# A change to a kernel

A Trainium2 kernel in raw Bass. Each change is traced through the code before it is run; then its result is given, and at the end why.

## The inputs

From the reference program:

~~~python
kernel_name = 'mk_decoder_postln_d1_seqx_r4_542f23'
~~~

The reference program's inputs, by name, type and shape:

~~~text
x: float32 [8, 512, 256]
ctx_1024: float32 [8, 512, 256]
L0_attn_Wqkv: float32 [256, 768]
L0_attn_Wout: float32 [256, 256]
L0_xattn_w_q: float32 [256, 256]
L0_xattn_b_q: float32 [256]
L0_xattn_w_k: float32 [256, 256]
L0_xattn_b_k: float32 [256]
L0_xattn_w_v: float32 [256, 256]
L0_xattn_b_v: float32 [256]
L0_xattn_w_o: float32 [256, 256]
L0_xattn_b_o: float32 [256]
L0_ffn_gate_w: float32 [8, 256]
L0_ffn_we_gate: float32 [8, 256, 256]
L0_ffn_we_up: float32 [8, 256, 256]
L0_ffn_we_down: float32 [8, 256, 256]
L0_ffn_ws_gate: float32 [512, 256]
L0_ffn_ws_up: float32 [512, 256]
L0_ffn_ws_down: float32 [256, 512]
~~~

## The kernel

This version passes the check below. Parts that the changes do not touch are left out, as marked.

~~~python
import concourse.bass as bass
from concourse import mybir
from contextlib import ExitStack
from dataclasses import dataclass, field
import numpy as np
F32 = mybir.dt.float32
F32R = mybir.dt.float32r
ALU = mybir.AluOpType
ACT = mybir.ActivationFunctionType
AX = mybir.AxisListType
P = 128
B, T, D = 8, 512, 256
H, HD = 16, 16
TT = T // P
FC = D // P
HG = 4
NG = H // HG
HM = H // FC
NSC, RING = 3, 4
# ... lines 20 to 25 left out
NMAX = H * TT
# ... lines 27 to 29 left out
HI, LO = 0, 1
# ... lines 31 to 33 left out
FIRST, SECOND = 0, 1
SELF, CROSS = 0, 1
LAG = 2
TASKS = {
# ... lines 38 to 74 left out
C6 = {
    0: [("ck", 0, 7)], 1: [("nm1", 1, 6), ("ot1", 0, 5)], 2: [("ot1", 1, 5), ("cq", 1, 7)],
    3: [("ot1", 2, 5), ("ck", 1, 7)], 4: [("ot1", 3, 5), ("cv", 0, 7)], 5: [("nm1", 2, 6), ("cv", 1, 7)], 7: [("nt1", 0, 5)],
    8: [("nt1", 1, 5)], 9: [("nm1", 3, 6), ("w1", 0, 5)], 10: [("w1", 1, 5)], 11: [("ln1", 0, 5)], 12: [("ln1", 1, 5)],
# ... lines 79 to 88 stand in the diff
       "ot0": TT, "ot1": TT, "nm0": NG, "nm1": NG, "x": 1, "c": 1}
SPLIT = ("q", "k", "ck", "cq", "xt", "nt0", "nt1", "nm0", "nm1", "x", "c")
# ... lines 91 to 95 left out
class Half:
# ... lines 97 to 132 left out
    def owners(self):
# ... lines 134 to 138 left out
    def base(self):
# ... lines 140 to 147 left out
    return kind in PER and kind not in ("x", "c")
def job_at(kind):
    return NM_AT if kind in ("nm0", "nm1") else JOB_AT
# ... lines 151 to 157 left out
        before = (CROSS, b - 3) if exists(b - 3) else (SELF, b - 1)
    else:
        before = (SELF, b + LAG) if exists(b + LAG) else (CROSS, b - 1)
# ... lines 161 to 167 left out
def first(k, before=None):
# ... lines 169 to 172 left out
def second(k, before=None):
# ... lines 174 to 181 left out
    own.table = {**own.table, 11: [("x", 0, 1)], 15: [("q", 0, 1)]}
# ... lines 183 to 192 left out
def behind_loop():
    s7, c4, c5, c6, c7 = (SELF, B - 1), (CROSS, B - 4), (CROSS, B - 3), (CROSS, B - 2), (CROSS, B - 1)
    seventh = first(B - 1, second(B - 2))
    seventh.table = {**seventh.table, **shifted(S7, B - 1)}
# ... lines 197 to 203 left out
    post = Half("post", shifted(TASKS[FIRST], B + 2), last, None, None, c7, c6, c7, result={14: B - 1})
    return [seventh, fifth, sixth, last, post]
def upto(kind, b, n):
    return b * PER[kind] + n + 1
def upto_x1b(b):
    return b * (TT + 1) + TT
def wait_alone(eng, s, value, met, least):
    value = value if isinstance(value, int) else eng.snap(eng.to_reg(value))
# ... lines 212 to 219 stand in the diff
        def sem(name):
            return ctx.enter_context(nc.semaphore(name))
        stage = sb("stage", [P, FC, SLOTS, T], F32R)
        nf = sb("nf", [P, 2, FC, T], F32R)
# ... lines 224 to 227 left out
        xg = sb("xg", [P, 2, FC, T], F32R)
        qk = sb("qk", [P, 2, H // 2, T], F32R)
        on = sb("on", [P, TT, D])
        res = sb("res", [P, TT, D])
# ... lines 232 to 238 stand in the diff
        xin = sb("xin", [P, TT, D])
        rot = res[:, :, :].rearrange("p (a u) d -> p a (u d)", a=2)
# ... lines 241 to 252 left out
        mhalf = sb("mhalf", [P, TT, 1])
        eps = sb("eps", [P, TT, 1])
# ... lines 255 to 262 stand in the diff
        consts_dma = sem("consts_dma")
        in_sem = {n: sem(f"{n}_in") for n in ("x", "c", "xin")}
        job_done = {k: sem(f"{k}_done") for k in PER if k not in ("x", "c")}
        read = {k: sem(f"{k}_read") for k in job_done}
        hi_done = {k: sem(f"{k}_hi") for k in SPLIT}
        lo_done = {k: sem(f"{k}_lo") if k in ("q", "k", "x", "c") else read[k] for k in SPLIT}
        sin_done = {k: sem(f"{k}_sin") for k in ("q", "k")}
        roped = {k: sem(f"{k}_roped") for k in ("q", "k")}
        self_out = [sem(f"self_out{m}") for m in range(FC)]
        cross_out = [sem(f"cross_out{m}") for m in range(FC)]
        stack_in = [[sem(f"stack_in{a}{g}") for g in range(NG)] for a in range(2)]
        smax_done, max_done, st_done, exp_done, pv_done, oev_done = (
# ... lines 275 to 288 left out
        def bank(slot):
            return ps_ring[:, slot, :]
        def is_ahead(b):
            return isinstance(b, int) and b >= B
# ... lines 293 to 308 left out
        def _(sp):
# ... lines 310 to 324 left out
            def stack(inst, before, g):
# ... lines 326 to 328 left out
                if before:
                    free = before[1] * NMAX + 4 * TT * (g + 1)
                    free = free if isinstance(free, int) else sp.snap(sp.to_reg(free))
# ... lines 332 to 346 left out
            shares = slots_x.rearrange("g p t d -> (g p t) d").rearrange("(k p a) d -> k p a d", k=B, p=P)
            def load_ahead(n):
                if n == 0:
                    sp.wait_ge(lo_done["c"], upto("c", B - 1, 0))
# ... lines 351 to 356 stand in the diff
                        sp.wait_ge(x2_out, AHEAD * 16)
                    if n == 2:
                        sp.wait_ge(roped["k"], upto("k", B - 1, 1))
                        sp.wait_ge(roped["q"], upto("q", B - 1, 1))
                    if n == 3:
                        sp.wait_ge(x1b_done, upto_x1b(B - 1))
                        sp.wait_ge(job_done["xt"], upto("xt", B - 1, 1))
                    sp.dma_start(rows_ahead(n - 1), x2_rows[n - 1, :, :, :]).then_inc(in_sem["xin"], 16)
# ... lines 365 to 425 left out
        def _(pool):
            nc.gpsimd.memset(ident[:, :], 0.0).then_inc(consts, 1)
            pool.wait_ge(consts, 1)
            nc.gpsimd.affine_select(out=ident[:, :], in_=ident[:, :], compare_op=ALU.not_equal, fill=1.0,
                                    base=0, pattern=[[-1, P]], channel_multiplier=1).then_inc(consts, 1)
# ... lines 431 to 440 left out
            def split_lo(kind, b, n, out, value, high):
                pool.wait_ge(hi_done[kind], upto(kind, b, n))
                nc.gpsimd.tensor_tensor(out, value, high.bitcast(F32), ALU.subtract).then_inc(lo_done[kind], 1)
            def half(h):
                for s in range(STEPS):
# ... lines 446 to 449 left out
                    for kind, n, b in h.table.get(s, []):
# ... lines 451 to 460 left out
                        if kind in ("qf", "kf"):
                            c = 0 if kind == "qf" else 1
# ... lines 463 to 469 stand in the diff
                            split_lo("c", b, 0, cf[:, LO, :, :], raw[:, :, :], cf[:, HI, :, :])
                        if kind in ("w0", "w1"):
# ... lines 472 to 497 left out
        def _(act):
# ... lines 499 to 515 left out
            def split_hi(kind, b, n, out, value, bias=None):
                if kind in job_done and kind not in ("q", "k"):
                    act.wait_ge(job_done[kind], upto(kind, b, n))
                if bias is None:
                    ins = nc.scalar.activation(out, value, ACT.Copy)
                else:
                    ins = nc.scalar.activation(out, value, ACT.Identity, bias=bias)
                ins.then_inc(hi_done[kind], 1)
# ... lines 524 to 541 left out
            def task(kind, n, b, slot):
# ... lines 543 to 550 left out
                if kind in ("v", "cv"):
                    a = SELF if kind == "v" else CROSS
                    room = values_room((a, b))
                    held = b - 2 if isinstance(b, int) and room != 2 and values_room((a, b - 1)) == 2 else b - 1
                    if exists(held) and room != 2:
                        act.wait_ge(pv_done[a], held * STEPS + STEPS)
                    act.wait_ge(job_done[kind], upto(kind, b, n))
                    nc.scalar.activation(va[:, room, 2 * n:2 * n + 2, :, 0:HD],
                                         bank(slot).rearrange("p (t h d) -> p t h d", t=2, h=H),
                                         ACT.Copy).then_inc(read[kind], 1)
                if kind == "x":
                    act.wait_ge(in_sem["x"], b * 16 + 16)
# ... lines 563 to 572 stand in the diff
                    split_hi("c", b, 0, cf[:, HI, :, :], raw[:, :, :])
                if kind in ("ln0", "ln1"):
# ... lines 575 to 608 left out
            def half(h):
                if h.name == "own0":
                    act.wait_ge(w_ready, 3)
                for s in range(STEPS):
# ... lines 613 to 627 left out
                    for j in range(HG):
# ... lines 629 to 632 left out
                        if h.cur:
                            a, b = h.cur
                            act.wait_ge(st_done[a], b * NMAX + HG * s + j + 1)
# ... lines 636 to 640 left out
                            nc.scalar.activation(prob[:, s % 2, j, :], ps_sc[:, score_bank(h.cur, HG * s + j), :],
                                                 ACT.Exp, scale=HD ** -0.5).then_inc(exp_done[a], 1)
                    if s == 0 and h.tail:
                        head_outputs(h.tail, h.older, NG - 1)
# ... lines 645 to 650 stand in the diff
            def weights_lo(of, at):
                dve.wait_ge(w_hi, at)
                nc.vector.tensor_tensor(w[:, LO, :, of], staged_self[:, :, of], w[:, HI, :, of].bitcast(F32),
                                        ALU.subtract).then_inc(w_ready, 1)
            weights_lo(QK, 2)
            def split_lo(kind, b, n, out, high, value, bias=None):
                dve.wait_ge(hi_done[kind], upto(kind, b, n))
                if bias is None:
                    ins = nc.vector.tensor_tensor(out, value, high.bitcast(F32), ALU.subtract)
                else:
                    ins = nc.vector.scalar_tensor_tensor(out=out, in0=value, scalar=bias, in1=high.bitcast(F32),
                                                         op0=ALU.add, op1=ALU.subtract)
                ins.then_inc(read[kind], 1)
# ... lines 664 to 779 left out
        def _(pe):
# ... lines 781 to 783 left out
            def products(out, pairs):
                parts = [(a, b) for a, b in ((HI, HI), (HI, LO), (LO, HI))]
                for n, (l, r) in enumerate(pairs):
                    for k, (a, b) in enumerate(parts):
                        ins = nc.tensor.matmul(out, l(a), r(b), start=(n == 0 and k == 0),
                                               stop=(n == len(pairs) - 1 and k == len(parts) - 1))
                return ins
            def free(user):
                if user and user[0] == "max":
                    (a, b), n = user[1:]
                    pe.wait_ge(max_done[a], b * NMAX + n + 1)
                elif user:
                    kind, n, b = user
                    pe.wait_ge(read[kind], upto(kind, b, n))
# ... lines 798 to 869 left out
            def head_outputs(inst, before, s):
# ... lines 871 to 875 left out
                if c == 0:
                    if g:
                        pe.wait_ge(oev_done[a], b * NG + g)
                    elif before:
                        pe.wait_ge(oev_done[before[0]], before[1] * NG + NG)
                for j in range(HG):
                    ins = nc.tensor.matmul(ps_out[32 * j:32 * j + 32, :], va[:, values_room(inst), c, HG * g + j, :],
# ... lines 883 to 888 stand in the diff
                if h.name == "own2":
                    pe.wait_ge(consts, 11)
                owners, slots = (h.before.owners() if h.before else [None] * RING), h.slots
# ... lines 892 to 896 left out
                for s in range(STEPS):
                    turn = h.maxima(s)
                    for j in range(HG):
# ... lines 900 to 907 left out
                            inst, n = turn[j]
                            scores_max(inst, n, take(("max", inst, n), ("max", inst[0], n)))
# ... lines 910 to 915 stand in the diff
EXPERTS = list(range(NE, NE + NSHARED)) + list(range(NE))
NX = len(EXPERTS)
I = 256
IC = I // P
CAP = -(-5 * B * T * 2 // (4 * NE))
PLACES = NE * CAP
CH = 256
CT = CH // P
NCH = CAP // CH
# ... lines 925 to 930 left out
SELECTED = 16
CHOSEN = 19
TOKENS = B * T
ROW_W, ROW_N = D, D + NE
# ... lines 935 to 941 stand in the diff
MARGIN = 4
# ... lines 943 to 946 left out
ROOMS = {"we": [3, 2, 3, FC, I], "x2f": [B, 2, FC, T], "weraw": [2, 3, FC, I]}
# ... lines 948 to 977 stand in the diff
        ym = sb("ym", [P, MARGIN, TT, D])
# ... lines 979 to 988 left out
        sel = sb("sel", [P, TT + 1, NE], BF16)
        carry = sb("carry", [P, 1, NE])
        xs = sb("xs", [P, NCH, CT, ROW])
        cw = sb("cw", [P, KEPT, CT, 1])
# ... lines 993 to 999 stand in the diff
            return sums_room[:, n, :, :]
        ps_gu = ctx.enter_context(nc.psum_tensor("ps_gu", [P, 4, T], F32))
        ps_dn = ctx.enter_context(nc.psum_tensor("ps_dn", [P, 2, T], F32))
        ps_t = ctx.enter_context(nc.psum_tensor("ps_t", [P, 2, T], F32))
# ... lines 1004 to 1018 stand in the diff
        xs_in = [sem(f"xs_in{c}") for c in range(NCH)]
        picked = sem("picked")
        added = [sem(f"added{c}") for c in range(NCH)]
        even_in = [sem(f"even_in{s}") for s in range(3)]
        both_done, total_done, moments_done, rstd_done, norm_done = (
            sem("both_done"), sem("total_done"), sem("moments_done"), sem("rstd2d"), sem("norm_done"))
        out_done = sem("out_done")
        TURNS, NJ = (B - AHEAD) * FC, len(JOBS)
# ... lines 1027 to 1031 left out
        def by_pairs(eng, count, body, unit=1):
# ... lines 1033 to 1052 left out
        def out_of_job(j, pair):
            return 2 * j + pair + 1 + (CT * CHUNKS if j >= LATE else 0)
# ... lines 1055 to 1061 stand in the diff
                return None
            n = e + 1 + NSHARED
            par = (j // NCH + 1) % 2
            return n, par, (kk + 1 if par else kk + 2) + 1
        even_rows = sums[0:TOKENS, :].rearrange("(i t p) d -> i p t d", t=TT, p=P)
        odd_rows = x2[0:TOKENS, :].rearrange("(i t p) d -> i p t d", t=TT, p=P)
        @block.sync
        def _(sp):
            def load_block(i):
# ... lines 1071 to 1084 stand in the diff
                    sp.wait_ge(scattered[i % HELD], PER_BLOCK * (i // HELD + 1))
                    if i + HELD == B - 1:
                        sp.wait_ge(x2_out, B * 16)
                    load_block(i + HELD)
                sp.wait_ge(ym_done, out_of_job(i, 1))
                sp.dma_start(even_rows[i], ym[:, i % MARGIN, :, :]).then_inc(sums_out[i % MARGIN], 16)
                if i < 3:
                    sp.wait_ge(w_lo, i + 2)
                    load_weights(i + 3, EXPERTS[i + 3])
            def load_chunk(g, c):
                sp.dma_start(xs[:, c, :, :], slots_x[g]).then_inc(xs_in[c], 16)
            for i in range(B - HELD, B):
                sp.wait_ge(scattered[i % HELD], PER_BLOCK * (i // HELD + 1))
            for g in range(NCH - 1):
                load_chunk(g, g)
            def chunk(kk, j):
# ... lines 1101 to 1112 stand in the diff
                sp.dma_start(total(n), even_rows[JOBS[B + n][0]]).then_inc(even_in[n // 3], 16)
            def load_odd(n):
                sp.dma_start(xin[:, n % HELD, :, 0:D], odd_rows[JOBS[B + n][0]]).then_inc(x_in[n % HELD], 16)
            for c in range(NCH):
                sp.wait_ge(added[c], 16 * CT * (NE - 1))
            sp.wait_ge(dn_done, of_chunk(CHUNKS - NCH - 1))
            for n in range(6):
                load_even(n)
            for c in range(NCH):
                sp.wait_ge(added[c], 16 * CT * NE)
# ... lines 1123 to 1134 left out
                sp.wait_ge(norm_done, TT * (n + 1))
                sp.dma_start(out[JOBS[B + n][0], :, :, :], total(n)).then_inc(out_done, 16)
# ... lines 1137 to 1155 stand in the diff
                if i < AHEAD:
                    pool.wait_ge(x_in[q], 16)
                pool.wait_ge(step_done, (i + 1) * ROUTE_STEPS)
# ... lines 1159 to 1162 left out
                            None, bounds_check=PLACES - 1, oob_is_err=False).then_inc(scattered[q], 16)
            def add(kk, j):
# ... lines 1165 to 1173 stand in the diff
                        ys[:, c, t, :], None, bounds_check=TOKENS + CAP - 1, oob_is_err=True, compute_op=ALU.add) \
                        .then_inc(added[c], 16)
# ... lines 1176 to 1178 left out
            def both(n):
                pool.wait_ge(even_in[n // 3], 16 * (2 if n // 3 == 2 else 3))
                pool.wait_ge(x_in[n % HELD], in_of_odd(n))
                nc.gpsimd.tensor_tensor(total(n), total(n), xin[:, n % HELD, :, 0:D], ALU.add).then_inc(both_done, 1)
            for n in range(2):
                both(n)
            for n in range(B):
# ... lines 1186 to 1196 left out
                pool.wait_ge(rstd_done, 4 * n + 3)
                nc.gpsimd.tensor_tensor(shift[:, q, :, :], shift[:, q, :, :], rstd[:, q, :, :], ALU.mult) \
# ... lines 1199 to 1206 stand in the diff
                                     wraw[:, par, :, :, :].rearrange("p a f i -> p (a f i)"),
                                     ACT.Copy).then_inc(w_hi, 1)
            def x_hi(i, f):
                act.wait_ge(xt_done, (i - AHEAD) * FC + f + 1)
                nc.scalar.activation(xf[:, i, HI, f, :], ps_t[:, 0, :], ACT.Copy).then_inc(xhi_done, 1)
            def table(function, i):
                nc.scalar.activation(warm[:, int(function == ACT.Exp), i:i + 1], eps[:, 0, :], function)
            def scores(i):
                act.wait_ge(shift_done, i + 1)
                nc.scalar.activation(r32[:, 1, :, :], r32[:, 0, :, :], ACT.Exp).then_inc(exp_done, 1)
# ... lines 1217 to 1223 left out
            def h_hi(j, c):
                act.wait_ge(h_done, of_job(j, c))
                if c == 0:
                    if j in (LATE, LATE + 1):
                        act.wait_ge(dn_done, of_chunk(CHUNKS - 2 + j - LATE))
                    elif j >= 2:
                        act.wait_ge(dn_done, of_job(j - 2, 1))
                nc.scalar.activation(hf[:, j % 2, HI, c, :], h[:, c, :], ACT.Copy).then_inc(hhi_done, 1)
            def keep(j):
                for pair in range(2):
# ... lines 1234 to 1236 left out
                    nc.scalar.activation(ym[:, j % MARGIN, 2 * pair:2 * pair + 2, :].rearrange("p t d -> p (t d)"),
                                         ps_dn[:, pair, :], ACT.Copy).then_inc(ym_done, 1)
            def keep_logits(i):
                act.wait_ge(products_done, i + 1)
# ... lines 1241 to 1249 stand in the diff
                if AHEAD <= i + 1 < B:
                    x_hi(i + 1, 0)
# ... lines 1252 to 1261 stand in the diff
                    scores(i + 1)
                    table(ACT.Silu, i + 1)
# ... lines 1264 to 1327 left out
            for n in range(6, B):
                norm(n)
# ... lines 1330 to 1341 stand in the diff
                                        ALU.subtract).then_inc(w_lo, 1)
            def x_lo(i, f):
                dve.wait_ge(xhi_done, (i - AHEAD) * FC + f + 1)
# ... lines 1345 to 1351 stand in the diff
            one, two = (choice[:, c, :, :] for c in range(2))
            number, first_place = (idx[:, c, :, :] for c in range(2))
            def wide(a):
                return a.to_broadcast([P, TT, NE])
            def make_step(i, done):
                def step(ins):
                    done[0] += 1
                    ins.then_inc(step_done, 1)
                    dve.wait_ge(step_done, i * ROUTE_STEPS + done[0])
                return step
            def choose(i):
                done = [0]
                step = make_step(i, done)
# ... lines 1365 to 1378 left out
                step(v.tensor_tensor(eq, rest, wide(top2), ALU.is_equal))
                step(v.tensor_tensor(cand, eq, number, ALU.mult))
                step(v.tensor_reduce(j2, cand, axis=AX.X, op=ALU.min))
# ... lines 1382 to 1387 stand in the diff
                assert done[0] == CHOSEN, done
            def take_counts(i):
                step = make_step(i, [CHOSEN])
                dve.wait_ge(cnt_done, i + 1)
                step(v.tensor_tensor(pos, counts[:, 0:TT, :], carry[:, :, :].to_broadcast([P, TT, NE]), ALU.add))
                v.tensor_tensor(carry[:, :, :], carry[:, :, :], counts[:, TT:TT + 1, :], ALU.add).then_inc(ready, 1)
            def place(i):
                q, done = i % HELD, [CHOSEN + 1]
                step = make_step(i, done)
# ... lines 1397 to 1412 left out
            def product(j, c):
                dve.wait_ge(silu_done, of_job(j, c))
                dve.wait_ge(gu_done, gu_of_job(j, 2 * c + 1))
                if j == LATE:
                    dve.wait_ge(hlo_done, of_chunk(CHUNKS - 2 + c))
                elif j:
                    dve.wait_ge(hlo_done, of_job(j - 1, c))
                nc.vector.tensor_tensor(h[:, c, :], ps_gu[:, 2 * c + 1, :], sg[:, c, :], ALU.mult).then_inc(h_done, 1)
            def h_lo(j, c):
                dve.wait_ge(hhi_done, of_job(j, c))
                nc.vector.tensor_tensor(hf[:, j % 2, LO, c, :], h[:, c, :], hf[:, j % 2, HI, c, :].bitcast(F32),
                                        ALU.subtract).then_inc(hlo_done, 1)
            choose(0)
# ... lines 1426 to 1439 stand in the diff
                    choose(i + 1)
            for j in range(B, LATE):
# ... lines 1442 to 1444 left out
            def pick(g, c, e):
                after(dve, added[c], 16 * CT * e)
                dve.wait_ge(xs_in[c], 16 * (e + 1))
                if is_chunk(g - 1):
                    dve.wait_ge(picked, PICKS * g)
# ... lines 1450 to 1501 left out
            for j in range(LATE, NJ):
                for c in range(IC):
                    product(j, c)
                    h_lo(j, c)
                    if (j, c) in MOMENTS_AT:
                        moments(MOMENTS_AT[j, c])
# ... lines 1508 to 1514 stand in the diff
                    for k, (a, b) in enumerate(parts):
                        ins = nc.tensor.matmul(o, l(a), r(b), start=(n == 0 and k == 0),
                                               stop=(n == len(pairs) - 1 and k == len(parts) - 1))
                return ins
            def turn(i, f):
                if f == 0:
                    pe.wait_ge(x_in[i % HELD], 16 * (i // HELD + 1))
# ... lines 1522 to 1526 left out
            def count(i):
                pe.wait_ge(step_done, i * ROUTE_STEPS + SELECTED)
                nc.tensor.matmul(counts[:, :, :], before[:, :], sel[:, :, :], start=True, stop=False)
                for d in range(1, TT + 1):
                    ins = nc.tensor.matmul(counts[:, d:, :], ones[:, :], sel[:, 0:TT + 1 - d, :], start=False,
                                           stop=(d == TT))
                ins.then_inc(cnt_done, 1)
            def gate_or_up(j, c, kind):
                i, n = JOBS[j]
                read = h_done if kind else silu_done
                if j == LATE:
                    pe.wait_ge(read, of_chunk(CHUNKS - 2 + c))
                elif j:
                    pe.wait_ge(read, of_job(j - 1, c))
                products(ps_gu[:, 2 * c + kind, :],
                         [(lambda a, f=f: weights[n][:, a, kind, f, P * c:P * c + P], lambda b, f=f: xf[:, i, b, f, :])
                          for f in range(FC)]).then_inc(gu_done, 1)
            def gate_up(j, c):
                for kind in range(2):
                    gate_or_up(j, c, kind)
            def down_pair(j, pair):
                i, n = JOBS[j]
                if pair == 0:
                    pe.wait_ge(hlo_done, of_job(j, IC - 1))
                if j == LATE:
                    pe.wait_ge(ym_done, out_of_chunk(CHUNKS - 2 + pair, CT - 1))
                elif j > B + MARGIN:
                    pe.wait_ge(total_done, 2 * (j - 1 - B) + pair + 1)
                elif j:
                    pe.wait_ge(ym_done, out_of_job(j - 1, pair))
                for half in range(2):
                    t = P * (2 * pair + half)
                    ins = products(ps_dn[:, pair, D * half:D * half + D],
                                   [(lambda a, c=c: hf[:, j % 2, a, c, t:t + P], lambda b, c=c: weights[n][:, b, 2, c, :])
                                    for c in range(IC)])
                ins.then_inc(dn_done, 1)
            def down(j):
                for pair in range(2):
                    down_pair(j, pair)
            def score(i):
                after(pe, xlo_done, (i - AHEAD) * FC + FC)
                products(ps_t[0:NE, 0, :], [(lambda a, f=f: wg[:, a, f, :], lambda b, f=f: xf[:, i, b, f, :])
                                            for f in range(FC)]).then_inc(products_done, 1)
            def turn_logits(i):
                pe.wait_ge(kept_done, i + 1)
                after(pe, ready, i + 2)
# ... lines 1573 to 1600 stand in the diff
                    pe.wait_ge(xlo_done, TURNS + g - 1)
                else:
                    pe.wait_ge(xlo_done, TURNS)
                    pe.wait_ge(ready, B + 2)
# ... lines 1605 to 1608 left out
                ins.then_inc(xt_done, 1)
# ... lines 1610 to 1647 left out
            for j in range(LATE + 1, NJ):
                for c in range(IC):
                    gate_up(j, c)
                down(j - 1)
# ... lines 1652 to 1667 stand in the diff
        return np.ascontiguousarray(a.reshape(a.shape[0], TT, P, D).transpose(0, 2, 1, 3))
    def by_feature(a):
        return np.ascontiguousarray(a.transpose(0, 2, 1).reshape(a.shape[0], FC, P, T).transpose(0, 2, 1, 3))
# ... lines 1671 to 1681 left out
    down = np.concatenate([f["L0_ffn_we_down"].transpose(0, 2, 1), shared(f["L0_ffn_ws_down"].T)])
    w_moe = np.ascontiguousarray(np.stack([gate, up, down], axis=1).reshape(NX, 3, FC, P, I).transpose(0, 3, 1, 2, 4))
# ... lines 1684 to 1696 left out
def kernel(**inputs):
# ... lines 1698 to 1703 left out
    scratch = {n: nc.dram_tensor(n, s, F32, kind="Internal").ap() for n, s in SCRATCH.items()}
# ... lines 1705 to 1708 left out
~~~

## The check

Each version is built for the chip and then run in the instruction-level simulator with its race detector on. The run must end, and the outputs must be finite and agree with the reference within bounds. A version can fail by a data race, a semaphore race, a deadlock, NaN or inf, wrong values, a read of memory that it has not written, or a refusal by the build. The simulator fills memory that was never written with NaN and refuses most reads of bytes that still belong to an earlier tile.

## Change 1, to the kernel above

~~~diff
--- before.py
+++ after.py
@@ -79,10 +79,11 @@
     13: [("nm1", 0, 7)], 14: [("x1b", 0, 7)],
 }
 AHEAD = 3
+GATE = B + 3
 C7 = {
-    0: [("c", 0, B)], 1: [("nm1", 1, 7), ("ot1", 0, 6)], 2: [("ot1", 1, 6)], 3: [("ot1", 2, 6)], 4: [("ot1", 3, 6)],
-    5: [("nm1", 2, 7), ("c", 0, B + 1)], 6: [("xt", 0, B), ("c", 0, B + 2)], 7: [("nt1", 0, 6)], 8: [("nt1", 1, 6)],
-    9: [("nm1", 3, 7), ("w1", 0, 6)], 10: [("w1", 1, 6)], 11: [("xt", 1, B), ("ln1", 0, 6)], 12: [("xt", 0, B + 1), ("ln1", 1, 6)],
+    0: [("c", 0, B)], 1: [("nm1", 1, 7), ("ot1", 0, 6)], 2: [("ot1", 1, 6)], 3: [("ot1", 2, 6)], 4: [("ot1", 3, 6), ("c", 0, B + 1)],
+    5: [("nm1", 2, 7)], 6: [("nt1", 0, 6)], 7: [("nt1", 1, 6)], 8: [("w1", 0, 6), ("c", 0, B + 2)],
+    9: [("nm1", 3, 7), ("w1", 1, 6), ("c", 0, B + 3)], 10: [("xt", 0, B), ("ln1", 0, 6)], 11: [("xt", 1, B), ("ln1", 1, 6)], 12: [("xt", 0, B + 1)],
     13: [("xt", 1, B + 1)], 14: [("xt", 0, B + 2), ("x1b", 0, 8)], 15: [("xt", 1, B + 2)],
 }
 PER = {"q": 2, "k": 2, "v": 2, "ck": 2, "cv": 2, "xt": 2, "cq": 2, "nt0": 2, "nt1": 2, "w0": 2, "w1": 2,
@@ -212,8 +213,10 @@
     eng.wait_ge(met, least)
     eng.wait_ge(s, value)
 def attention_phase(nc, x, xT, cT, w_att, tables, b_cols, bo_rows, x2, hbm_self, hbm_cross, slots_x, sums,
-                    w_first, x2_out, rooms):
+                    w_first, w_gate, index, numbers, x2_out, rooms, held, made):
     expert_rooms, block_rooms, raw_rooms = rooms
+    ident, wg, wgraw, idx, tok, spare, by_expert = held
+    gu_done, products_done, kept_done, logits_done = made
     with ExitStack() as ctx:
         def sb(name, shape, dt=F32):
             return ctx.enter_context(nc.sbuf_tensor(name, shape, dt))
@@ -232,7 +235,6 @@
         raw = sb("raw", [P, FC, T])
         cosq = sb("cosq", [P, 2, T])
         w = sb("w", [P, 2, FC, NW], F32R)
-        ident = sb("ident", [P, P])
         trig = sb("trig", [P, 2, T])
         bcol = sb("bcol", [P, 3, FC])
         bo = sb("bo", [P, D])
@@ -255,8 +257,8 @@
         zeros = sb("zeros", [P, ROW])
         one = sb("one", [P, 1])
         ps_sc = ctx.enter_context(nc.psum_tensor("ps_sc", [P, NSC, T], F32))
+        ps_out = ctx.enter_context(nc.psum_tensor("ps_out", [P, T], F32))
         ps_ring = ctx.enter_context(nc.psum_tensor("ps_ring", [P, RING, T], F32))
-        ps_out = ctx.enter_context(nc.psum_tensor("ps_out", [P, T], F32))
         x2_rows = x2[0:B * T, :].rearrange("(i t p) d -> i p t d", t=TT, p=P)
         raw_w = [sem("raw_w0"), sem("raw_w1")]
         w_hi, w_ready, consts = sem("w_hi"), sem("w_ready"), sem("consts")
@@ -351,6 +353,10 @@
                     sp.wait_ge(lo_done["k"], upto("k", B - 1, 1))
                     sp.wait_ge(lo_done["q"], upto("q", B - 1, 1))
                     sp.dma_start(raw_rooms[:, 0, :, :, :], w_first).then_inc(in_sem["c"], 16)
+                    sp.dma_start(wgraw[:, :, :], w_gate).then_inc(in_sem["c"], 16)
+                    sp.dma_start(idx[:, :, :, :], index).then_inc(in_sem["c"], 16)
+                    sp.dma_start(tok[:, :, :], numbers[:, 0:TT, :]).then_inc(in_sem["c"], 16)
+                    sp.dma_start(spare[:, :, :, :].rearrange("p c t o -> p (c t) o"), numbers[:, TT:, :]).then_inc(in_sem["c"], 16)
                 else:
                     if n == 1:
                         sp.wait_ge(read["w0"], upto("w0", B - 1, 1))
@@ -463,7 +469,9 @@
                             split_lo(kind[0], b, n, stage[:, n, 2 * c + LO, :], cosq[:, c, :], stage[:, n, 2 * c, :])
                         if kind == "x":
                             split_lo("x", b, 0, xf[:, LO, :, :], raw[:, :, :], xf[:, HI, :, :])
-                        if kind == "c" and is_ahead(b):
+                        if kind == "c" and is_ahead(b) and b == GATE:
+                            split_lo("c", b, 0, wg[:, LO, :, :], wgraw[:, :, :], wg[:, HI, :, :])
+                        elif kind == "c" and is_ahead(b):
                             split_lo("c", b, 0, expert_rooms[:, 0, LO, b - B, :, :], raw_rooms[:, 0, b - B, :, :],
                                      expert_rooms[:, 0, HI, b - B, :, :])
                         elif kind == "c":
@@ -563,10 +571,13 @@
                     wait_done(act, job_done["v"], "v", b - 1, 1)
                     split_hi("x", b, 0, xf[:, HI, :, :], raw[:, :, :])
                 if kind == "c" and is_ahead(b):
-                    act.wait_ge(in_sem["c"], B * 16 + 16)
+                    act.wait_ge(in_sem["c"], B * 16 + 16 * 5)
                     for m in range(FC):
                         act.wait_ge(cross_out[m], B * 16)
-                    split_hi("c", b, 0, expert_rooms[:, 0, HI, b - B, :, :], raw_rooms[:, 0, b - B, :, :])
+                    if b == GATE:
+                        split_hi("c", b, 0, wg[:, HI, :, :], wgraw[:, :, :])
+                    else:
+                        split_hi("c", b, 0, expert_rooms[:, 0, HI, b - B, :, :], raw_rooms[:, 0, b - B, :, :])
                 elif kind == "c":
                     act.wait_ge(in_sem["c"], b * 16 + 16)
                     wait_done(act, job_done["cv"], "cv", b - 1, 1)
@@ -645,6 +656,8 @@
                     if h.cur and s % TT == 0 and s:
                         head_outputs(h.cur, h.prv, s // TT - 1)
             every_period(act, half)
+            act.wait_ge(products_done, 1)
+            nc.scalar.activation(by_expert[:, :], bank(2)[0:NE, :], ACT.Copy).then_inc(kept_done, 1)
         @block.vector
         def _(dve):
             nc.vector.memset(qk[32:SIDE, 1, :, :].bitcast(F32), 1.0).then_inc(w_ready, 1)
@@ -883,6 +896,24 @@
                                            prob[:, s % 2, j, :], start=(c == 0), stop=(c == TT - 1),
                                            tile_position=(0, 32 * j))
                 ins.then_inc(pv_done[a], 1)
+            def first_block(c, kind):
+                if (c, kind) == (0, 0):
+                    pe.wait_ge(lo_done["c"], upto("c", GATE, 0))
+                    pe.wait_ge(lo_done["xt"], upto("xt", B, 1))
+                    pe.wait_ge(exp_done[CROSS], B * NMAX)
+                    pe.wait_ge(oev_done[CROSS], B * NG)
+                out = (ps_sc[:, 0, :], ps_sc[:, 1, :], ps_sc[:, 2, :], ps_out[:, :])[2 * c + kind]
+                products(out, [(lambda a, f=f: expert_rooms[:, 0, a, kind, f, P * c:P * c + P],
+                                lambda p, f=f: block_rooms[:, 0, p, f, :]) for f in range(FC)]).then_inc(gu_done, 1)
+            def first_logits(owners):
+                free(owners[2])
+                products(bank(2)[0:NE, :], [(lambda a, f=f: wg[:, a, f, :], lambda p, f=f: block_rooms[:, 0, p, f, :])
+                                            for f in range(FC)]).then_inc(products_done, 1)
+                free(owners[3])
+                pe.wait_ge(kept_done, 1)
+                for t in range(TT):
+                    ins = nc.tensor.transpose(bank(3)[:, NE * t:NE * t + NE], by_expert[:, P * t:P * t + P], ident[0:NE, 0:NE])
+                ins.then_inc(logits_done, 1)
             def half(h):
                 if h.name == "own0":
                     pe.wait_ge(consts, 10)
@@ -910,6 +941,14 @@
                         for kind, n, b in h.table.get(s, []):
                             if is_job(kind) and j == job_at(kind):
                                 job(kind, n, b, take((kind, n, b), (kind, n)))
+                    if h.name == "post" and s == 4:
+                        first_block(0, 0)
+                    if h.name == "post" and s == 8:
+                        first_block(0, 1)
+                    if h.name == "post" and s == 10:
+                        first_block(1, 0)
+                        first_block(1, 1)
+                        first_logits(owners)
             every_period(pe, half)
 NE = 8
 NSHARED = 2
@@ -935,7 +974,7 @@
 ROW = D + 2 * NE
 PICKS = 3
 KEPT = NCH
-HELD = 3
+HELD = 4
 EARLY = 2
 JOBS = [(i, 0) for i in range(B)] + [(i, 1) for i in range(B - EARLY, B)] + [(i, 1) for i in range(B - EARLY)]
 LATE = B + EARLY
@@ -948,30 +987,26 @@
 def rooms_ahead(nc):
     with ExitStack() as ctx:
         return [ctx.enter_context(nc.sbuf_tensor(name, [P] + ROOMS[name], F32 if name == "weraw" else F32R)) for name in ROOMS]
-def moe_phase(nc, x2, slots_x, sums, w_moe, w_gate, index, numbers, out, x2_out, rooms):
+def moe_phase(nc, x2, slots_x, sums, w_moe, out, x2_out, rooms, held, made):
     with ExitStack() as ctx:
         def sb(name, shape, dt=F32):
             return ctx.enter_context(nc.sbuf_tensor(name, shape, dt))
         expert_rooms, xf, wraw = rooms
+        ident, wg, wgraw, idx, tok, spare, by_expert = held
+        gu_done, products_done, kept_done, logits_done = made
         sums_room = sb("totals", [P, 9, TT, D])
         for name in ("x2f", "weraw"):
             sb("held_" + name, [P] + ROOMS[name])
         def sem(name):
             return ctx.enter_context(nc.semaphore(name))
         w1 = sb("we1", [P, 2, 3, FC, I], F32R)
-        wg = sb("wg", [P, 2, FC, NE], F32R)
-        wgraw = sb("wgraw", [P, FC, NE])
-        ident = sb("ident2", [P, P])
         before = sb("before", [P, P], BF16)
         ones = sb("ones", [P, P], BF16)
-        idx = sb("idx", [P, 2, TT, NE])
         mhalf = sb("mhalf2", [P, TT, 1])
         mone = sb("mone", [P, TT, 1])
         eps = sb("eps2", [P, TT, 1])
         warm = sb("warm", [P, 2, B])
         xin = sb("x2in", [P, HELD, TT, ROW])
-        tok = sb("tok", [P, TT, 1])
-        spare = sb("spare", [P, NCH, CT, 1])
         sg = sb("sg", [P, 2, T])
         h = sb("h", [P, 2, T])
         hf = sb("hf", [P, 2, 2, IC, T], F32R)
@@ -993,7 +1028,6 @@
         extra = sb("extra", [P, CT, 1])
         dest = sb("dest", [P, KEPT, CT], U32)
         ys = sb("ys", [P, NCH, CT, D])
-        by_expert = sb("by_expert", [NE, T])
         w0, w2, w3 = (expert_rooms[:, k, :, :, :, :] for k in range(3))
         weights = (w0, w1[:, :, :, :, :], w2, w3)
         def total(n):
@@ -1004,15 +1038,13 @@
         logits = ps_t[:, 1, 0:TT * NE].rearrange("p (t e) -> p t e", t=TT)
         counts = ps_t[:, 1, P:P + (TT + 1) * NE].rearrange("p (t e) -> p t e", e=NE)
         w_in = [sem("w_in0"), sem("w_in1")]
-        idx_in = sem("idx_in")
         w_hi, w_lo, consts, ready = sem("we_hi"), sem("we_lo"), sem("consts2"), sem("ready")
         x_in = [sem(f"x2_in{q}") for q in range(HELD)]
         xt_done, xhi_done, xlo_done = sem("xt2_done"), sem("xhi_done"), sem("xlo_done")
-        products_done, kept_done = sem("products_done"), sem("kept_done")
-        logits_done, shift_done, exp_done, step_done, cnt_done = (
-            sem("logits_done"), sem("shift_done"), sem("rexp_done"), sem("step_done"), sem("cnt_done"))
-        gu_done, silu_done, h_done, hhi_done, hlo_done = (
-            sem("gu_done"), sem("silu_done"), sem("h_done"), sem("hhi_done"), sem("hlo_done"))
+        shift_done, exp_done, step_done, cnt_done = (
+            sem("shift_done"), sem("rexp_done"), sem("step_done"), sem("cnt_done"))
+        silu_done, h_done, hhi_done, hlo_done = (
+            sem("silu_done"), sem("h_done"), sem("hhi_done"), sem("hlo_done"))
         dn_done, ym_done = sem("dn_done"), sem("ym_done")
         sums_out = [sem(f"sums_out{q}") for q in range(MARGIN)]
         scattered = [sem(f"scattered{q}") for q in range(HELD)]
@@ -1055,7 +1087,7 @@
         def out_of_chunk(g, t):
             return 2 * LATE + CT * g + t + 1
         def in_of_odd(n):
-            return 16 * (len(range(n % HELD, B, HELD)) + n // HELD + 1)
+            return 16 * (B // HELD + n // HELD + 1)
         def split_next(kk, j):
             e, c = 2 * kk + j // NCH, j % NCH
             if c != 2 or (isinstance(e, int) and not 1 <= e < NE - 1):
@@ -1071,14 +1103,11 @@
                 sp.dma_start(xin[:, i % HELD, :, 0:D], odd_rows[i]).then_inc(x_in[i % HELD], 16)
             def load_weights(n, expert):
                 sp.dma_start(wraw[:, n % 2, :, :, :], w_moe[expert]).then_inc(w_in[n % 2], 16)
-            sp.dma_start(wgraw[:, :, :], w_gate).then_inc(idx_in, 16)
-            sp.dma_start(idx[:, :, :, :], index).then_inc(idx_in, 16)
-            sp.dma_start(tok[:, :, :], numbers[:, 0:TT, :]).then_inc(idx_in, 16)
-            sp.dma_start(spare[:, :, :, :].rearrange("p c t o -> p (c t) o"), numbers[:, TT:, :]).then_inc(idx_in, 16)
             load_block(0)
             load_weights(1, EXPERTS[1])
             load_block(1)
             load_block(2)
+            load_block(3)
             load_weights(2, EXPERTS[2])
             for i in range(B):
                 if i + HELD < B:
@@ -1101,12 +1130,12 @@
                 g = chunk_of(kk, j)
                 if is_chunk(g + NCH - 1):
                     if is_chunk(g - 1):
-                        wait_alone(sp, picked, PICKS * g, idx_in, 64)
-                        wait_alone(sp, xt_done, TURNS + g, idx_in, 64)
+                        wait_alone(sp, picked, PICKS * g, x_in[0], 16)
+                        wait_alone(sp, xt_done, TURNS + g, x_in[0], 16)
                     load_chunk(g + NCH - 1, (j - 1) % NCH)
                 e = 2 * kk + j // NCH
                 if j % NCH == 3 and (not isinstance(e, int) or 1 <= e < NE - 3):
-                    wait_alone(sp, w_lo, e + 2 + NSHARED, idx_in, 64)
+                    wait_alone(sp, w_lo, e + 2 + NSHARED, x_in[0], 16)
                     load_weights((j // NCH + 3) % 2, e + 3)
             by_pairs(sp, CHUNKS, chunk, NCH)
             def load_even(n):
@@ -1137,19 +1166,16 @@
             sp.wait_ge(out_done, 16 * B)
         @block.gpsimd
         def _(pool):
-            nc.gpsimd.memset(ident[:, :], 0.0).then_inc(consts, 1)
             nc.gpsimd.memset(before[:, :], 1.0).then_inc(consts, 1)
             nc.gpsimd.memset(ones[:, :], 1.0).then_inc(consts, 1)
             nc.gpsimd.memset(mhalf[:, :, :], -0.5).then_inc(consts, 1)
             nc.gpsimd.memset(eps[:, :, :], EPS).then_inc(consts, 1)
             nc.gpsimd.memset(xin[:, :, :, D:ROW], 0.0).then_inc(consts, 1)
             nc.gpsimd.memset(mone[:, :, :], -1.0).then_inc(consts, 1)
-            pool.wait_ge(consts, 7)
-            nc.gpsimd.affine_select(out=ident[:, :], in_=ident[:, :], compare_op=ALU.not_equal, fill=1.0,
-                                    base=0, pattern=[[-1, P]], channel_multiplier=1).then_inc(consts, 1)
+            pool.wait_ge(consts, 6)
             nc.gpsimd.affine_select(out=before[:, :], in_=before[:, :], compare_op=ALU.is_gt, fill=0.0,
                                     base=0, pattern=[[1, P]], channel_multiplier=-1).then_inc(consts, 1)
-            pool.wait_ge(consts, 9)
+            pool.wait_ge(consts, 7)
             rows_x = slots_x.rearrange("g p t d -> (g p t) d")
             for i in range(B):
                 q = i % HELD
@@ -1165,9 +1191,9 @@
                 g, c, e = chunk_of(kk, j), j % NCH, 2 * kk + j // NCH
                 if c == 0 and is_chunk(g - 2 * NCH):
                     for n in range(NCH):
-                        wait_alone(pool, added[n], 16 * CT * (e - 1), consts, 9)
-                wait_alone(pool, picked, PICKS * (g + 1), consts, 9)
-                wait_alone(pool, ym_done, out_of_chunk(g, CT - 1), consts, 9)
+                        wait_alone(pool, added[n], 16 * CT * (e - 1), consts, 7)
+                wait_alone(pool, picked, PICKS * (g + 1), consts, 7)
+                wait_alone(pool, ym_done, out_of_chunk(g, CT - 1), consts, 7)
                 for t in range(CT):
                     nc.gpsimd.indirect_dma_start(
                         x2 if j // NCH else sums, bass.IndirectOffsetOnAxis(ap=dest[:, c, t:t + 1], axis=0),
@@ -1199,8 +1225,6 @@
                     .then_inc(rstd_done, 1)
         @block.scalar
         def _(act):
-            act.wait_ge(idx_in, 64)
-            nc.scalar.activation(wg[:, HI, :, :], wgraw[:, :, :], ACT.Copy).then_inc(w_hi, 2)
             def split_hi(at, par, loaded):
                 act.wait_ge(w_in[par], 16 * (loaded - 1 + par))
                 nc.scalar.activation(weights[at][:, HI, :, :, :].rearrange("p a f i -> p (a f i)"),
@@ -1241,9 +1265,7 @@
                 if i:
                     act.wait_ge(logits_done, i)
                 nc.scalar.activation(by_expert[:, :], ps_t[0:NE, 0, :], ACT.Copy).then_inc(kept_done, 1)
-            act.wait_ge(consts, 9)
-            keep_logits(0)
-            table(ACT.Exp, 0)
+            act.wait_ge(consts, 7)
             scores(0)
             table(ACT.Silu, 0)
             for i in range(B):
@@ -1252,10 +1274,13 @@
                 gate(i, 0)
                 if AHEAD <= i + 1 < B:
                     x_hi(i + 1, 1)
-                h_hi(i, 0)
+                if i:
+                    h_hi(i, 0)
                 gate(i, 1)
                 if i + 1 < B:
                     keep_logits(i + 1)
+                if i == 0:
+                    h_hi(0, 0)
                 h_hi(i, 1)
                 if i + 1 < B:
                     table(ACT.Exp, i + 1)
@@ -1330,12 +1355,9 @@
         @block.vector
         def _(dve):
             nc.vector.memset(sel[:, TT, :], 0.0).then_inc(w_lo, 1)
-            nc.vector.memset(carry[:, :, :], 0.0).then_inc(ready, 1)
-            dve.wait_ge(w_hi, 2)
-            nc.vector.tensor_tensor(wg[:, LO, :, :], wgraw[:, :, :], wg[:, HI, :, :].bitcast(F32), ALU.subtract) \
-                .then_inc(ready, 1)
+            nc.vector.memset(carry[:, :, :], 0.0).then_inc(ready, 2)
             def split_lo(at, par, n):
-                dve.wait_ge(w_hi, n + 2)
+                dve.wait_ge(w_hi, n)
                 nc.vector.tensor_tensor(weights[at][:, LO, :, :, :].rearrange("p a f i -> p (a f i)"),
                                         wraw[:, par, :, :, :].rearrange("p a f i -> p (a f i)"),
                                         weights[at][:, HI, :, :, :].rearrange("p a f i -> p (a f i)").bitcast(F32),
@@ -1345,7 +1367,6 @@
                 nc.vector.tensor_tensor(xf[:, i, LO, f, :], ps_t[:, 0, :], xf[:, i, HI, f, :].bitcast(F32),
                                         ALU.subtract).then_inc(xlo_done, 1)
             dve.wait_ge(ready, 2)
-            dve.wait_ge(idx_in, 64)
             v = nc.vector
             mx, total_e, inv, top1, j1, top2, j2, den = (r4[:, k, :, :] for k in range(8))
             shifted, e, s, eq, cand, rest, pos, past, weight = (r32[:, k, :, :] for k in range(9))
@@ -1382,6 +1403,9 @@
                 step(v.tensor_tensor(two, number, wide(j2), ALU.is_equal))
                 step(v.tensor_tensor(sel[:, 0:TT, :], one, two, ALU.add))
                 assert done[0] == SELECTED, done
+            def weigh_choice(i):
+                done = [SELECTED]
+                step = make_step(i, done)
                 step(v.scalar_tensor_tensor(out=den, in0=top1, scalar=1e-20, in1=top2, op0=ALU.add, op1=ALU.add))
                 step(v.reciprocal(inv, den))
                 step(v.tensor_tensor(weight, s, wide(inv), ALU.mult))
@@ -1426,14 +1450,20 @@
             for i in range(B):
                 if AHEAD <= i + 1 < B:
                     x_lo(i + 1, 0)
+                weigh_choice(i)
                 product(i, 0)
+                if i == 0:
+                    product(0, 1)
                 if AHEAD <= i + 1 < B:
                     x_lo(i + 1, 1)
                 h_lo(i, 0)
+                if i == 0:
+                    h_lo(0, 1)
                 take_counts(i)
                 place(i)
-                product(i, 1)
-                h_lo(i, 1)
+                if i:
+                    product(i, 1)
+                    h_lo(i, 1)
                 if 1 <= i < 4:
                     split_lo(i, i % 2, i)
                 if i + 1 < B:
@@ -1508,7 +1538,6 @@
             moments(B - 1)
         @block.tensor
         def _(pe):
-            pe.wait_ge(consts, 9)
             def products(o, pairs):
                 parts = ((HI, HI), (HI, LO), (LO, HI))
                 for n, (l, r) in enumerate(pairs):
@@ -1573,28 +1602,33 @@
                 for t in range(TT):
                     ins = nc.tensor.transpose(logits[:, t, :], by_expert[:, P * t:P * t + P], ident[0:NE, 0:NE])
                 ins.then_inc(logits_done, 1)
-            pe.wait_ge(ready, 2)
-            score(0)
-            for i in range(B):
-                if AHEAD <= i + 1 < B:
+            score(1)
+            gate_or_up(1, 0, 0)
+            pe.wait_ge(consts, 7)
+            count(0)
+            gate_or_up(1, 0, 1)
+            gate_or_up(1, 1, 0)
+            turn_logits(1)
+            gate_or_up(1, 1, 1)
+            score(2)
+            down(0)
+            count(1)
+            turn_logits(2)
+            for i in range(2, B):
+                if i + 1 < B:
                     turn(i + 1, 0)
-                gate_or_up(i, 0, 0)
-                if i == 0:
-                    turn_logits(0)
-                gate_or_up(i, 0, 1)
-                if AHEAD <= i + 1 < B:
+                gate_up(i, 0)
+                if i + 1 < B:
                     turn(i + 1, 1)
                 gate_or_up(i, 1, 0)
                 count(i)
                 gate_or_up(i, 1, 1)
                 if i + 1 < B:
                     score(i + 1)
-                if i:
-                    down_pair(i - 1, 0)
+                down_pair(i - 1, 0)
                 if i + 1 < B:
                     turn_logits(i + 1)
-                if i:
-                    down_pair(i - 1, 1)
+                down_pair(i - 1, 1)
             def chunk_turn(g, p, c, e):
                 pe.wait_ge(xs_in[c], 16 * (e + 1))
                 if is_chunk(g - 2):
@@ -1652,16 +1686,19 @@
             down(NJ - 1)
 SCRATCH = {"x2": [TOKENS + CAP, D], "hbm_self": [FC, P, SLOTS, T], "hbm_cross": [FC, P, SLOTS, T],
            "slots_x": [CHUNKS, P, CT, ROW], "sums": [TOKENS + CAP, D]}
+HELD_ROOMS = {"ident": [P, P], "wg": [P, 2, FC, NE], "wgraw": [P, FC, NE], "idx": [P, 2, TT, NE], "tok": [P, TT, 1],
+              "spare": [P, NCH, CT, 1], "by_expert": [NE, T]}
 def program(nc, ap, scratch, out):
     with ExitStack() as ctx:
-        x2_out, rooms = ctx.enter_context(nc.semaphore("x2_out")), rooms_ahead(nc)
-        phases(nc, ap, scratch, out, x2_out, rooms)
-def phases(nc, ap, scratch, out, x2_out, rooms):
+        x2_out = ctx.enter_context(nc.semaphore("x2_out"))
+        made = [ctx.enter_context(nc.semaphore(n)) for n in ("gu_done", "products_done", "kept_done", "logits_done")]
+        held = [ctx.enter_context(nc.sbuf_tensor(n, shape, F32R if n == "wg" else F32)) for n, shape in HELD_ROOMS.items()]
+        phases(nc, ap, scratch, out, x2_out, rooms_ahead(nc), held, made)
+def phases(nc, ap, scratch, out, x2_out, rooms, held, made):
     attention_phase(nc, ap["x"], ap["xT"], ap["cT"], ap["w_att"], ap["tables"], ap["b_cols"], ap["bo_rows"],
                     scratch["x2"], scratch["hbm_self"], scratch["hbm_cross"], scratch["slots_x"],
-                    scratch["sums"], ap["w_moe"][EXPERTS[0]], x2_out, rooms)
-    moe_phase(nc, scratch["x2"], scratch["slots_x"], scratch["sums"], ap["w_moe"], ap["w_gate"], ap["index"],
-              ap["numbers"], out, x2_out, rooms)
+                    scratch["sums"], ap["w_moe"][EXPERTS[0]], ap["w_gate"], ap["index"], ap["numbers"], x2_out, rooms, held, made)
+    moe_phase(nc, scratch["x2"], scratch["slots_x"], scratch["sums"], ap["w_moe"], out, x2_out, rooms, held, made)
 def layout(inp):
     f = {k: np.asarray(v) for k, v in inp.items()}
     def by_token(a):
~~~

### Trace

1. Diff in order.
 - C7 moves `c`, `nt1`, `w1`, `xt`, `ln1`; `GATE = B+3 = 11` is added.
 - Seven SBUF rooms and four semaphores are now allocated before both phases. `ps_out` is allocated before `ps_ring`.
 - Attention's SP issues four more DMAs on `in_sem["c"]`; pool and act split `wg`; act makes `by_expert`; PE gains `first_block` and `first_logits`.
 - MoE: `HELD` 3 to 4, `idx_in` gone, `consts` totals 9 to 7, `w_hi` and `ready` recounted, `weigh_choice` split out of `choose`, and the PE, act and DVE prologues reordered.

2. SBUF. Held rooms take 512 + 128 + 64 + 256 + 16 + 40 + 2048 = 3064 B per partition (CAP = 1280, NCH = 5, CT = 2). Of this, `ident` was already present in the attention phase, and all seven were already present in MoE. `xin` grows by 4·272·4 = 4352 B. Do the overlay rooms still coincide? `we` is 3·2·3·2·256·4 = 36864 B and `totals` is 9·4·256·4 = 36864 B. Held rooms come before `rooms_ahead(nc)`, so rooms, attention and MoE start from the same shifted base. The old `ident` stood behind `w`. Its removal moves only what follows, and raw room 0 is guarded by the `c`, `q` and `k` waits, not by any use of `w`. The grand total cannot be formed from the printed lines.

3. PSUM. Attention: `ps_sc` 0–2, `ps_out` 3, `ps_ring` 4–7. MoE: `ps_gu` 0–3, `ps_dn` 4–5, `ps_t` 6–7. `first_block` indexes by `2*c+kind`, so it fills banks 0..3 as `ps_gu[:, 2*c+kind]`. `bank(2)` is `ps_t[:,0]` and `bank(3)` is `ps_t[:,1]`; columns `NE*t` match the `logits` view. Placement agrees.

4. Attention loads. `in_sem["c"]` ends at 8·16 + 5·16 = 208, and act waits `B*16 + 16*5` = 208. Could a partial count pass? The value is the full sum, so no partial count meets it. `wgraw`, `idx`, `tok` and `spare` are all written before that wait is met.

5. `c` counts. C7 lists B, B+1, B+2, B+3 in rising order (steps 0, 4, 8, 9), so hi and lo reach 12 = `upto("c", GATE, 0)`. Pool's first branch for GATE splits `wg`; act's does likewise. `c` is no PE job. Expert room writes go into the first 12288 B, behind the `cross_out[m]` waits that stay.

6. `first_block(0,0)` at post step 4. It waits `lo_done["xt"]` 18 (C7 step 11), `exp_done[CROSS]` 512 and `oev_done[CROSS]` 32. The first covers `block_rooms[:,0]`, the second the last reader of `ps_sc`, the third the last reader of `ps_out`. Act evacuates the tail at post step 0, so no producer is behind PE step 4. All four products use `start=True` on their own bank.

7. `first_logits`. `free(owners[2])` and `free(owners[3])` cover earlier ring users. PE then waits `kept_done` 1, which act gives only after its entire `every_period`. Would act need a PE job from post steps 11–15? `ln1` is not in PER, so it is no PE job. C7's analogous last jobs are `w1`. The post table comes from `TASKS[FIRST]`, whose lines are left out; no printed line shows a later job. Left open at low weight.

8. MoE PE start. `score(1)` writes bank 6; act's read of that bank preceded `kept_done` 1, on which PE waited. `xlo_done` threshold is -2, the same kind of nonpositive value as the old `score(0)`. `gate_or_up(1,0,0)` waits for silu of job 0; act runs `scores(0)` then `gate(0,0)`, with `gu_done` already 4. `count(0)` waits step 16, exactly the end of the shortened `choose(0)`.

9. Run of i = 0. Act: gate(0,0), gate(0,1), `keep_logits(1)` (products 2 from `score(1)`, `logits_done` 1), then `h_hi(0,0)`, `h_hi(0,1)`. DVE: `weigh_choice(0)`, product(0,0), product(0,1), h_lo twice, `take_counts(0)`. PE: gate_or_up(1,0,1) needs h_done (0,0); gate_or_up(1,1,0) needs silu (0,1); `turn_logits(1)` needs kept 2 and `ready` 3. `ready` starts at 2 from one memset and `take_counts(0)` makes it 3. Could DVE be stuck before that? h_lo needs act, whose `keep_logits(1)` needs only the earlier `score(1)`. No cycle.

10. Run of i = 1. `choose(1)` gets `logits_done` 2. PE goes to `score(2)`, `down(0)` (hlo of job 0 is complete), `count(1)`. Act runs gate(1,0), h_hi(1,0), gate(1,1), `keep_logits(2)` with products 3. DVE's `take_counts(1)` needs `count(1)`, which sits behind `down(0)` but needs no later DVE work. `turn_logits(2)` needs `ready` 4, given there. From i = 2 the old order resumes; `turn(3,0)` still follows `turn_logits(2)`. At i = 7 no turn, score or logits is issued.

11. Bank 7 sharing. `count(0)` starts after step 16, past all logits reads; `turn_logits(1)` follows `ready` 3, past all counts reads. `sel` is rewritten only after `cnt_done`.

12. Removed waits. DVE's first logits once came through PE's `consts` wait, and now do not. Which constants could DVE then touch early? After the exponent it depends on act, which waits `consts` 7; `take_counts` depends on PE's `consts` 7. The few steps before `shift_done` are partly hidden; no printed DVE line there reads a MoE constant. Six memsets plus one affine_select give 7. `ident` and `wg` come from the attention phase.

13. HELD = 4. `load_block(3)` fills slot 3; loop loads i+4 run to 7 at i = 3, where the `x2_out` wait sits. `in_of_odd`: each slot gets 2 block loads, so 16·(2 + n//4 + 1) is right. Pool's x_in waits for i < 3 remain, and block 3 is ordered through `turn`, which waits `x_in[3]` 16. `x_in[0]` ≥ 16 as the always-met condition can be met only by its first load, as the second is issued after `scattered[0]`.

14. Other counts. `w_hi` lost its 2, and `split_lo` now waits n. `weigh_choice` supplies steps 17–19 under CHOSEN = 19, before `place`. `ready` B+2 on the PE is consistent.

15. Forecast. The riskiest access is the PE write to banks 0–3 and 6–7 during post; `exp_done`, `oev_done` and `free(owners[...])` close it. The open points are the hidden post table behind `kept_done` and the total of SBUF. No printed line shows a fault, so a pass is expected.

Verdict before the run: it passes the check (chance of passing: 77 in 100).

### Result

The version read memory that it had not written, or went out of bounds.

~~~text
RuntimeError: Attempt to read data for psum tensor ps_t (id: 6) accessed memory that's potentially conflicting with
  - ps_ring (line 261, 
~~~

## Trying a fix

The message, cut after `ps_ring (line 261,`, refuses a read through `ps_t` of bytes last written through `ps_ring`, allocated on that line. `first_logits` transposes into `bank(3)`, PSUM bank 7, under the name `ps_ring`. MoE reads these bytes for `choose(0)` through `logits`, a view of `ps_t[:, 1]`; that `choose(0)` is the refused reader is likely, as its reading lines are left out. The added transpose into `bank(3)` sets it off: equal addresses do not make it the same tensor. `first_block` repeats the slip, writing banks 0 to 3 as `ps_sc` and `ps_out` for readers of `ps_gu`. A repair must give producer and reader one tensor, as `rooms_ahead` does for SBUF. Allocating the three PSUM tensors ahead mends both; moving the products back into MoE would undo the change.

~~~diff
--- before.py
+++ after.py
@@ -217,5 +217,5 @@
     expert_rooms, block_rooms, raw_rooms = rooms
     ident, wg, wgraw, idx, tok, spare, by_expert = held
-    gu_done, products_done, kept_done, logits_done = made
+    gu_done, products_done, kept_done, logits_done, ps_gu, ps_dn, ps_t = made
     with ExitStack() as ctx:
         def sb(name, shape, dt=F32):
@@ -658,5 +658,5 @@
             every_period(act, half)
             act.wait_ge(products_done, 1)
-            nc.scalar.activation(by_expert[:, :], bank(2)[0:NE, :], ACT.Copy).then_inc(kept_done, 1)
+            nc.scalar.activation(by_expert[:, :], ps_t[0:NE, 0, :], ACT.Copy).then_inc(kept_done, 1)
         @block.vector
         def _(dve):
@@ -903,15 +903,15 @@
                     pe.wait_ge(exp_done[CROSS], B * NMAX)
                     pe.wait_ge(oev_done[CROSS], B * NG)
-                out = (ps_sc[:, 0, :], ps_sc[:, 1, :], ps_sc[:, 2, :], ps_out[:, :])[2 * c + kind]
-                products(out, [(lambda a, f=f: expert_rooms[:, 0, a, kind, f, P * c:P * c + P],
+                products(ps_gu[:, 2 * c + kind, :],
+                         [(lambda a, f=f: expert_rooms[:, 0, a, kind, f, P * c:P * c + P],
                                 lambda p, f=f: block_rooms[:, 0, p, f, :]) for f in range(FC)]).then_inc(gu_done, 1)
             def first_logits(owners):
                 free(owners[2])
-                products(bank(2)[0:NE, :], [(lambda a, f=f: wg[:, a, f, :], lambda p, f=f: block_rooms[:, 0, p, f, :])
+                products(ps_t[0:NE, 0, :], [(lambda a, f=f: wg[:, a, f, :], lambda p, f=f: block_rooms[:, 0, p, f, :])
                                             for f in range(FC)]).then_inc(products_done, 1)
                 free(owners[3])
                 pe.wait_ge(kept_done, 1)
                 for t in range(TT):
-                    ins = nc.tensor.transpose(bank(3)[:, NE * t:NE * t + NE], by_expert[:, P * t:P * t + P], ident[0:NE, 0:NE])
+                    ins = nc.tensor.transpose(ps_t[:, 1, NE * t:NE * t + NE], by_expert[:, P * t:P * t + P], ident[0:NE, 0:NE])
                 ins.then_inc(logits_done, 1)
             def half(h):
@@ -988,4 +988,8 @@
     with ExitStack() as ctx:
         return [ctx.enter_context(nc.sbuf_tensor(name, [P] + ROOMS[name], F32 if name == "weraw" else F32R)) for name in ROOMS]
+def banks_ahead(nc):
+    with ExitStack() as ctx:
+        return [ctx.enter_context(nc.psum_tensor(name, [P, banks, T], F32))
+                for name, banks in (("ps_gu", 4), ("ps_dn", 2), ("ps_t", 2))]
 def moe_phase(nc, x2, slots_x, sums, w_moe, out, x2_out, rooms, held, made):
     with ExitStack() as ctx:
@@ -994,5 +998,5 @@
         expert_rooms, xf, wraw = rooms
         ident, wg, wgraw, idx, tok, spare, by_expert = held
-        gu_done, products_done, kept_done, logits_done = made
+        gu_done, products_done, kept_done, logits_done, ps_gu, ps_dn, ps_t = made
         sums_room = sb("totals", [P, 9, TT, D])
         for name in ("x2f", "weraw"):
@@ -1033,7 +1037,4 @@
         def total(n):
             return sums_room[:, n, :, :]
-        ps_gu = ctx.enter_context(nc.psum_tensor("ps_gu", [P, 4, T], F32))
-        ps_dn = ctx.enter_context(nc.psum_tensor("ps_dn", [P, 2, T], F32))
-        ps_t = ctx.enter_context(nc.psum_tensor("ps_t", [P, 2, T], F32))
         logits = ps_t[:, 1, 0:TT * NE].rearrange("p (t e) -> p t e", t=TT)
         counts = ps_t[:, 1, P:P + (TT + 1) * NE].rearrange("p (t e) -> p t e", e=NE)
@@ -1693,4 +1694,5 @@
         x2_out = ctx.enter_context(nc.semaphore("x2_out"))
         made = [ctx.enter_context(nc.semaphore(n)) for n in ("gu_done", "products_done", "kept_done", "logits_done")]
+        made += banks_ahead(nc)
         held = [ctx.enter_context(nc.sbuf_tensor(n, shape, F32R if n == "wg" else F32)) for n, shape in HELD_ROOMS.items()]
         phases(nc, ap, scratch, out, x2_out, rooms_ahead(nc), held, made)
~~~

The early products, the transposes, the copy into `by_expert` and the MoE readers now all go through `ps_gu` and `ps_t`. The tensors take banks 0 to 3, 4 to 5 and 6 to 7 and are released before attention allocates its own eight, so the addresses stay and no wait changes. The existing SBUF rooms use this pattern; that PSUM handles survive release alike is the new risk. A race or an ordering fault in the rearranged MoE opening may have been hidden by the first refusal. Chance of passing: 83 in 100.

The patched version passed the check.

The run confirms that one set of tensors, shared by writers and readers, clears the refusal and that nothing hidden behind it fails; the patched version was not run on a chip. The patch changes the names through which the banks are accessed. Banks, instructions and waits stay as they were, so it quiets the check over a program that does the same, and it gives up no overlap. The hunk for `first_block` was not tested alone.

## Why change 1 failed

The check's rule decides: most reads of bytes that still belong to an earlier tile are refused, and this read is one of them. Before the change, `score(0)` and `turn_logits(0)` wrote block 0's logits inside `moe_phase`, through the same `ps_t` that its readers use, and the gate and up products went through `ps_gu`.

By the bank arithmetic a chip would read the right bytes: the Trainium skill's PSUM page ties the accumulate bits to physical PSUM, shared by aliasing tensors. Only the checker objects; a chip was not run.

The trace in hindsight. Step 3 went wrong. It closed with "Placement agrees", assumed that equal addresses suffice to hand data from one tensor to another, and never asked under which name the bytes were written. The printed code showed the difference: `rooms` and `held` reach `moe_phase` as handles, while `ps_gu` and `ps_t` are allocated anew there by `nc.psum_tensor`. The check's text states the ownership rule.

Step 9 built on the gap: its run of i = 0 starts from `gate(0,0)`, which step 8 let proceed with `gu_done` already 4, with no check of the name. Step 15 singled out the right banks but closed them with `exp_done`, `oev_done` and `free(owners[...])`, which order accesses and do not transfer ownership. Its "No printed line shows a fault" was false: the printed transpose into `bank(3)` and the printed view `logits` of `ps_t` name different tensors.

The recounted numbers hold: 3064 B, 4352 B, 36864 B, 208, 18, 512, 32. The two points that step 15 left open, the hidden post table and the SBUF total, did no harm, since the patched version passed with both as they were.

To carry over. When a change hands data over by placing two separately allocated tensors on the same bytes, check that the reader uses the tensor, or a view of the tensor, through which the bytes were written. Matching addresses and complete waits do not satisfy a checker that tracks ownership.
